# A change to a kernel

A Trainium2 kernel in raw Bass. Each change is traced through the code before it is run; then its result is given, and at the end why.

## The inputs

From the reference program:

~~~python
kernel_name = 'mk_conv_attn_hybrid_d2_conv_nhwc128_r4_d35eea'
~~~

The reference program's inputs, by name, type and shape:

~~~text
x: float32 [16, 32, 32, 32]
L0_conv_bias: float32 [1, 32, 1, 1]
L0_conv_up_filter: float32 [1, 1, 12, 12]
L0_conv_dn_filter: float32 [1, 1, 12, 12]
L1_attn_Wq: float32 [32, 32]
L1_attn_Wk: float32 [32, 32]
L1_attn_Wv: float32 [32, 32]
L1_ffn_gate_w: float32 [16, 32]
L1_ffn_gate_b: float32 [16]
L1_ffn_weight1: float32 [16, 33, 128]
L1_ffn_weight2: float32 [16, 129, 32]
~~~

## The kernel

This version passes the check below. Parts that the changes do not touch are left out, as marked.

~~~python
from contextlib import ExitStack
import numpy as np
import concourse.bass as bass
from concourse import mybir
F32 = mybir.dt.float32
F16 = mybir.dt.float16
BF16 = mybir.dt.bfloat16
ALU = mybir.AluOpType
ACT = mybir.ActivationFunctionType
X = mybir.AxisListType.X
B, H, W, C = 16, 32, 32, 32
S = H * W
P = 128
R = P // C
JW = W // R
BC = H * JW
GB = 4
G = B // GB
KT = S // P
HB = KT // R
TAPS = 12
NS = 7
SPAN = NS + R - 1
AROWS = 2 * NS + 1
TROW = 128
UP_AT, DN_AT = 58, 57
EW = 2 * W + 1
E_ = 16
HID = 128
GE = GB * E_
TOP = 8
SLOT = 1024
BANK = 512
NEG = -1.0e30
SLOPE, GAIN = 0.2, float(np.sqrt(2.0))
EPS = 1e-5
PACK = [[8], [7, 1], [6, 2], [5, 3], [4]]
NU = len(PACK)
def packed(u):
    at, out = 0, []
    for n in PACK[u]:
        out.append((n, at))
        at += n * P
    return out
UCOLS = [sum(p) * P for p in PACK]
UOFF = [sum(UCOLS[:u]) for u in range(NU)]
PCOLS = sum(UCOLS)
PLACE = {KT - n: UOFF[u] + at for u in range(NU) for n, at in packed(u)}
C_ID, C_Q, C_QREP, C_MASK, C_AVG, C_BD, C_BDE, C_HALF, C_SUM, C_COLS = 0, 128, 256, 384, 512, 640, 644, 648, 650, 652
def constants():
# ... lines 51 to 57 left out
    t[:C, C_QREP:C_QREP + P] = np.tile(q, (1, R))
    t[:, C_MASK:C_MASK + P] = np.triu(np.full((P, P), NEG), 1)
    t[:, C_AVG:C_AVG + P] = np.tile(np.eye(C), (R, R)) / R
# ... lines 61 to 63 left out
    t[C - 1::C, C_SUM:C_SUM + 2] = np.kron(np.eye(2), np.ones((2, 1)))
    return t
def schedule():
    ev = [("xT", 0), ("small", 0), ("gn_mean", 0), ("small", 1), ("gn_var", 0), ("small", 2), ("xT", 1), ("normalise", 0),
          ("xT", 2), ("xT", 3), ("dnT", 0), ("gn_mean", 1), ("gn_var", 1), ("normalise", 1)]
    for t in range(-7, B + 6):
        def on(n):
            return 0 <= n < B
        def put(batch, *e):
            if on(batch):
                ev.append(e)
        g5, g6, g7, g8 = ((t - k) // GB if (t - k) % GB == 0 and on(t - k) else None for k in (5, 6, 7, 8))
        if g5 is not None:
            ev += [("proj", g5, 0), ("proj", g5, 1), ("mean", g5)]
        put(t + 1, "score", t + 1, 0)
        put(t, "shift", t)
        if g5 is not None:
            ev.append(("dev", g5))
        if g7 is not None:
            ev += [("logit_exp", g7)]
        put(t + 7, "up", t + 7)
        put(t, "prob", t, 0)
        if g6 is not None:
            ev += [("uT", g6)]
        if g7 is not None:
            ev += [("route", g7)]
        put(t + 1, "score", t + 1, 1)
        put(t, "prob", t, 1)
        put(t, "low", t, 0)
        if g6 is not None:
            ev += [("logits", g6)]
        put(t + 7, "leak", t + 7)
        put(t - 1, "pv", t - 1)
        put(t + 1, "score", t + 1, 2)
        put(t, "prob", t, 2)
        put(t, "low", t, 1)
        if g6 is not None:
            ev += [("logit_max", g6)]
        if g8 is not None:
            ev += [("wT", g8)]
        put(t + 2, "zK", t + 2)
        put(t + 6, "down", t + 6)
        put(t + 1, "score", t + 1, 3)
        put(t, "prob", t, 3)
        put(t, "low", t, 2)
        put(t + 2, "yQ", t + 2)
        if g8 is not None:
            ev += [("pool", g8)]
        put(t + 1, "score", t + 1, 4)
        put(t, "prob", t, 4)
        put(t, "low", t, 3)
        put(t + 2, "zV", t + 2)
        if (t + 3) % GB == 0 and on(t + 3):
            g = (t + 3) // GB
            ev += [("tok", g), ("centred", g)]
        put(t + 1, "minus_max", t + 1)
        put(t, "low", t, 4)
        if (t + 3) % GB == 0 and on(t + 3):
            ev += [("split_z", g)]
            if g + 2 < G:
                ev += [("gn_mean", g + 2), ("gn_var", g + 2), ("normalise", g + 2)]
    ev += [("hidden", 0), ("experts", 0), ("turned", 0)] + [("scatter", g) for g in range(G)]
    return ev
EVENTS = schedule()
ON_A = ("xT", "small", "dnT", "gn_mean", "gn_var", "proj", "score", "uT", "shift", "down", "wT", "pool", "centred", "yQ",
        "experts", "turned", "scatter")
ON_B = ("up", "prob", "logits", "pv", "tok", "zK", "zV", "hidden")
A = {e: n for n, e in enumerate(e for e in EVENTS if e[0] in ON_A)}
BU = {e: n for n, e in enumerate(e for e in EVENTS if e[0] in ON_B)}
def hybrid_kernel(nc, x, bias, up_filter, dn_filter, Wq, Wk, Wv, gate_w, gate_b, weight1, weight2, out):
    def by_token(v):
        return v.rearrange("b h w c -> b (h w) c").rearrange("(g b) (a p r) c -> g p b a (r c)", g=G, a=2, r=R)
    x_tokens, out_tokens = by_token(x), by_token(out)
    cst_dram = nc.inline_tensor(constants(), name="shape_constants").ap()
    tables = nc.dram_tensor("filter_tables", (2, AROWS, TROW), F32, kind="Internal").ap()
    with ExitStack() as ctx:
        def sb(name, shape, dt=F32):
            return ctx.enter_context(nc.sbuf_tensor(name, shape, dt))
        def sem(name):
            return ctx.enter_context(nc.semaphore(name))
        cst = sb("cst", [P, C_COLS])
        ident = cst[:, C_ID:C_ID + P]
        ident_b = sb("ident_b", [P, P], BF16)
        mask_b = sb("mask_b", [P, P], BF16)
        ident_h = sb("ident_h", [P, P], F16)
# ... lines 149 to 160 left out
        UU = sb("UU", [P, SPAN, 2, 2 * W])
        D = sb("D", [P, NS, C])
        DD = sb("DD", [P, SPAN, R, C])
        y = sb("y", [P, 2, R, BC])
        tF = sb("tF", [P, SLOT])
        sq_z = sb("sq_z", [P, SLOT])
        zss = sb("zss", [P, 32])
        zrstd = sb("zrstd", [P, 32])
        z32 = sb("z32", [P, 32, C])
        z4 = sb("z4", [P, 32, 4, C], F16)
        zK = sb("zK", [P, 3, S], F16)
        yQ = sb("yQ", [P, 3, S], F16)
        zV = sb("zV", [P, 3, KT, 2 * C], F16)
        negmax = sb("negmax", [P, 2, KT])
        M4 = sb("M4", [P, KT, 4, C], F16)
        e32 = sb("e32", [P, 2, SLOT])
        Pp = sb("Pp", [P, 2, 2, PCOLS], F16)
        oT = sb("oT", [P, 2, S])
        t2_all = sb("t2_all", [P, G, SLOT])
        uT = sb("uT", [P, S])
# ... lines 181 to 193 left out
        wT = sb("wT", [P, KT, GE])
# ... lines 195 to 206 left out
        BB = sb("BB", [P, 4, C], F16)
# ... lines 208 to 213 left out
        def early_part(rows, at, n, a):
            return early[0:rows, at:at + a * n].rearrange("p (a t) -> p a t", a=a)
        upE = early_part(P, 0, EW, AROWS)
        upD = early_part(P, 1024, 2 * W, AROWS)
        dnE = early_part(C, 2048, 2 * W, AROWS)
        U = early[:, 3072:3072 + NS * P].rearrange("p (m q t) -> p m q t", m=NS, q=2)
# ... lines 220 to 223 left out
        psA = ctx.enter_context(nc.psum_tensor("psA", [P, 2, SLOT], F32))
        psB = ctx.enter_context(nc.psum_tensor("psB", [P, 2, SLOT], F32))
        def slot(e):
            return psA[:, A[e] % 2, :] if e in A else psB[:, BU[e] % 2, :]
# ... lines 228 to 232 left out
        dn_reversed = sem("dn_reversed")
        tables_stored = sem("tables_stored")
        toeplitz_loaded = sem("toeplitz_loaded")
        pads_zero = sem("pads_zero")
        fills_ready = sem("fills_ready")
        power_ready = sem("power_ready")
        masks_ready = sem("masks_ready")
        a_filled, a_drained = sem("a_filled"), sem("a_drained")
        b_filled, b_drained = sem("b_filled"), sem("b_drained")
        U_ready = sem("U_ready")
        UU_ready = sem("UU_ready")
        DD_ready = sem("DD_ready")
        stats_ready = sem("stats_ready")
        g_rstd = sem("g_rstd")
        xn_ready = sem("xn_ready")
        xin_ready = sem("xin_ready")
        y_ready = sem("y_ready")
        z_squared = sem("z_squared")
        z_var, z_rstd = sem("z_var"), sem("z_rstd")
        z_split = sem("z_split")
        z4_ready = sem("z4_ready")
        y_high = sem("y_high")
        max_ready = sem("max_ready")
        low_ready = sem("low_ready")
        t2_mean = sem("t2_mean")
        t2_centred = sem("t2_centred")
        t2_squared = sem("t2_squared")
# ... lines 260 to 265 left out
        result = sem("result")
        stored = sem("stored")
        dve_chain = sem("dve_chain")
        block = ctx.enter_context(nc.Block())
        @block.sync
        def _(sp):
            sp.dma_start(x_all[:, 0, :].rearrange("p (b a n) -> p b a n", b=GB, a=2), x_tokens[0]).then_inc(x_loaded[0], 16)
            sp.dma_start(cst[:, :], cst_dram).then_inc(cst_loaded, 16)
            sp.dma_start(wq_sb[:, :], Wq).then_inc(proj_loaded, 16)
            sp.dma_start(wk_sb[:, :], Wk).then_inc(proj_loaded, 16)
            sp.dma_start(wv_sb[:, :], Wv).then_inc(proj_loaded, 16)
            for b in range(GB):
                sp.dma_start(gw_sb[:, b, :], gate_w).then_inc(proj_loaded, 16)
            for g in range(1, G):
                sp.dma_start(x_all[:, g, :].rearrange("p (b a n) -> p b a n", b=GB, a=2), x_tokens[g]).then_inc(x_loaded[g], 16)
            for b in range(GB):
                sp.dma_start(gb_sb[E_ * b:E_ * b + E_, :], gate_b.rearrange("(e a) -> e a", a=1)).then_inc(proj_loaded, 16)
            sp.wait_ge(a_filled, A["down", B - 1] + 1)
            sp.dma_start(w1_sb, weight1.rearrange("e d h -> d e h")).then_inc(ffn_loaded, 16)
            sp.dma_start(w2_sb, weight2[:, 0:HID, :].rearrange("e h o -> h e o")).then_inc(ffn_loaded, 16)
            sp.dma_start(w2b_sb, weight2[:, HID:HID + 1, :].rearrange("e h o -> h e o")).then_inc(ffn_loaded, 16)
            for g in range(G):
                sp.wait_ge(result, g + 1)
                sp.dma_start(out_tokens[g], x_all[:, g, :].rearrange("p (b a n) -> p b a n", b=GB, a=2)).then_inc(stored, 16)
            sp.wait_ge(stored, 16 * G)
        @block.gpsimd
        def _(pool):
            nc.gpsimd.memset(pads[:, :, :], 0.0).then_inc(pads_zero, 1)
            nc.gpsimd.memset(dnrow[:, :], 0.0).then_inc(pads_zero, 1)
            nc.gpsimd.memset(power[:, :], -0.5).then_inc(power_ready, 1)
            nc.gpsimd.memset(UU[:, :, :, :], 0.0).then_inc(fills_ready, 1)
            nc.gpsimd.memset(DD[:, :, :, :], 0.0).then_inc(fills_ready, 1)
            nc.gpsimd.memset(z32[:, :, :], 1.0).then_inc(fills_ready, 1)
            nc.gpsimd.memset(M4[:, :, :, :], 0.0).then_inc(fills_ready, 1)
            nc.gpsimd.memset(pooled[:, :, :], 1.0).then_inc(fills_ready, 1)
            nc.gpsimd.memset(ones[:, :], 1.0).then_inc(fills_ready, 1)
            pool.wait_ge(power_ready, 1)
            def inverse_root(v, n):
                return nc.gpsimd.tensor_tensor(v, v, power[:, 0:1].broadcast_to([P, n]), ALU.pow)
            def image_input(g):
                pool.wait_ge(xn_ready, g + 1)
                if g == 0:
                    pool.wait_ge(filters_loaded, 48)
                if g >= 2:
                    pool.wait_ge(b_filled, BU["up", GB * (g - 1) - 1] + 1)
                nc.gpsimd.tensor_tensor(xin[:, g % 2, :].rearrange("p (b h j) -> p b h j", b=GB, h=H),
                                        x_all[:, g, :].rearrange("p (b h j) -> p b h j", b=GB, h=H),
                                        biasr[:, :].unsqueeze(1).unsqueeze(3).broadcast_to([P, GB, H, JW]),
                                        ALU.add).then_inc(xin_ready, 1)
            for e in EVENTS:
                name, g = e[0], e[1]
                if name == "gn_var":
                    pool.wait_ge(a_drained, A["gn_var", g] + 1)
                    inverse_root(grstd[:, g, :], GB).then_inc(g_rstd, 1)
                elif name == "normalise":
                    image_input(g)
                elif name == "centred":
                    pool.wait_ge(z_var, g + 1)
                    inverse_root(zrstd[:, :], 32).then_inc(z_rstd, 1)
                elif name == "split_z":
                    pool.wait_ge(z_split, g + 1)
                    nc.gpsimd.tensor_copy(z4[:, :, 2:4, :], z4[:, :, 0:2, :]).then_inc(z4_ready, 1)
                elif name == "mean":
                    pool.wait_ge(t2_mean, g + 1)
                    if g >= 1:
                        pool.wait_ge(a_filled, A["pool", g - 1] + 1)
                    nc.gpsimd.tensor_tensor(u[:, :, :].rearrange("p k (b c) -> p b k c", b=GB),
                                            t2_all[:, g, :].rearrange("p (b k c) -> p b k c", b=GB, k=KT),
                                            nmean[:, :].rearrange("p (b k) -> p b k", b=GB).unsqueeze(3).broadcast_to([P, GB, KT, C]),
                                            ALU.add).then_inc(t2_centred, 1)
                elif name == "dev":
                    v = u[:, :, :].rearrange("p k (b c) -> p (k b) c", c=C)
                    pool.wait_ge(t2_var, g + 1)
                    inverse_root(urstd[:, :], 32).then_inc(t2_rstd, 1)
                    pool.wait_ge(t2_rstd, g + 1)
                    nc.gpsimd.tensor_tensor(v, v, urstd[:, :].unsqueeze(2).broadcast_to([P, 32, C]), ALU.mult).then_inc(u_ready, 1)
        @block.scalar
        def _(act):
# ... lines 344 to 349 left out
            act.dma_start(tables.rearrange("f a t -> a f t"), pads[0:AROWS, :, :]).then_inc(tables_stored, 16)
            act.wait_ge(tables_stored, 16)
            up_src = bass.AP(tensor=tables.tensor, offset=0, ap=[[2, C], [TROW, AROWS], [1, EW]])
            dn_src = bass.AP(tensor=tables.tensor, offset=AROWS * TROW, ap=[[2, C], [TROW, AROWS], [1, 2 * W]])
            for b in range(R):
                act.dma_start(upE[C * b:C * b + C, :, :], up_src).then_inc(toeplitz_loaded, 16)
            act.dma_start(dnE[:, :, :], dn_src).then_inc(toeplitz_loaded, 16)
            for e in EVENTS:
                name, n = e[0], e[1]
                if e in BU:
                    act.wait_ge(b_filled, BU[e] + 1)
                if name == "up":
                    if n >= 2:
                        act.wait_ge(a_filled, A["down", n - 2] + 1)
                    nc.scalar.activation(y[:, n % 2, :, :].rearrange("p t n -> p (t n)"), slot(e), ACT.Copy).then_inc(b_drained, 1)
                elif name == "tok":
                    nc.scalar.activation(t2_all[:, n, :], slot(e), ACT.Copy).then_inc(b_drained, 1)
                elif name == "centred":
                    act.wait_ge(a_filled, A[e] + 1)
                    if n >= 1:
                        act.wait_ge(z_var, n)
                    nc.scalar.activation(sq_z[:, :], slot(e), ACT.Square).then_inc(z_squared, 1)
                elif name == "zK":
                    src = slot(e).bitcast(F16)[:, 0:S].rearrange("p (a r q) -> p a r q", a=2, r=R)
                    nc.scalar.activation(zK[:, n % 3, :].rearrange("p (a q r) -> p a r q", a=2, r=R), src,
                                         ACT.Copy).then_inc(b_drained, 1)
                elif name == "zV":
                    nc.scalar.activation(zV[:, n % 3, :, :].rearrange("p k d -> p (k d)"), slot(e).bitcast(F16)[:, 0:KT * 2 * C],
                                         ACT.Copy).then_inc(b_drained, 1)
                elif name == "yQ":
                    act.wait_ge(a_filled, A[e] + 1)
                    nc.scalar.activation(yQ[:, n % 3, :], slot(e), ACT.Copy).then_inc(y_high, 1)
                elif name == "prob":
                    m = NU * n + e[2]
                    if m >= 2:
                        act.wait_ge(low_ready, m - 1)
                    N = UCOLS[e[2]]
                    nc.scalar.activation(e32[:, m % 2, 0:N], slot(e)[:, 0:N], ACT.Exp)
                    nc.scalar.activation(Pp[:, n % 2, 0, UOFF[e[2]]:UOFF[e[2]] + N], slot(e)[:, 0:N], ACT.Exp).then_inc(b_drained, 1)
                elif name == "pv":
                    nc.scalar.activation(oT[64 * (n % 2):64 * (n % 2) + 64, n // 2 % 2, :], slot(e)[0:64, :],
                                         ACT.Copy).then_inc(b_drained, 1)
                elif name == "mean":
                    act.wait_ge(t2_centred, n + 1)
# ... lines 394 to 404 left out
        def _(dve):
            chained = [0]
            def link(ins):
                chained[0] += 1
                ins.then_inc(dve_chain, 1)
                dve.wait_ge(dve_chain, chained[0])
            def blocks(n, m, like, first=C_BD):
                return cst[0:like, first:first + n].unsqueeze(2).broadcast_to([like, n, m])
            dve.wait_ge(filters_loaded, 48)
            nc.vector.tensor_copy(pads[:, 1, DN_AT:DN_AT + TAPS], dnrow[:, ::-1]).then_inc(dn_reversed, 1)
            dve.wait_ge(cst_loaded, 16)
            nc.vector.tensor_copy(ident_b[:, :], ident).then_inc(masks_ready, 1)
            nc.vector.tensor_copy(mask_b[:, :], cst[:, C_MASK:C_MASK + P]).then_inc(masks_ready, 1)
            nc.vector.tensor_copy(ident_h[:, :], ident).then_inc(masks_ready, 1)
            for e in EVENTS:
                name, n = e[0], e[1]
                if e in A and name not in ("centred", "yQ"):
                    dve.wait_ge(a_filled, A[e] + 1)
                s = slot(e) if e in A else None
                if name == "xT":
                    nc.vector.tensor_copy(xF_all[:, n, :], s).then_inc(a_drained, 1)
                    dve.wait_ge(a_drained, A[e] + 1)
                    for b in range(GB):
                        link(nc.vector.bn_stats(stats[:, :], xF_all[:, n, BC * b:BC * b + BC]))
# ... lines 429 to 439 left out
                elif name == "normalise":
# ... lines 441 to 443 left out
                        ins = nc.vector.tensor_scalar(x_all[:, n, r], xF_all[:, n, r], gmean[:, n, b:b + 1], grstd[:, n, b:b + 1],
                                                      ALU.subtract, ALU.mult)
                    ins.then_inc(xn_ready, 1)
                    if n == 0:
                        dve.wait_ge(toeplitz_loaded, 16 * 5)
                        link(nc.vector.tensor_tensor(upD, upE[:, :, 0:2 * W], upE[:, :, 1:2 * W + 1], ALU.add))
                        nc.vector.tensor_tensor(U[:, :, 0, :], upD[:, 1:2 * NS:2, :], upD[:, 2:2 * NS + 1:2, :], ALU.add).then_inc(U_ready, 1)
                        nc.vector.tensor_tensor(U[:, :, 1, :], upD[:, 0:2 * NS - 1:2, :], upD[:, 1:2 * NS:2, :], ALU.add).then_inc(U_ready, 1)
                        dve.wait_ge(U_ready, 2)
                        dve.wait_ge(fills_ready, 6)
                        for r in range(R):
                            q = slice(C * r, C * r + C)
                            nc.vector.tensor_copy(UU[q, R - 1 - r:R - 1 - r + NS, :, :], U[q, :, :, :]).then_inc(UU_ready, 1)
                elif name == "small" and n == 0:
                    link(nc.vector.tensor_copy(wvT[:, :], s[0:C, 0:C]))
                    link(nc.vector.tensor_copy(A_sb[:, :], s[0:C, P:P + C]))
                    nc.vector.tensor_tensor(gateT[:, :, :], s[:, BANK:BANK + E_].unsqueeze(1).broadcast_to([P, GB, E_]),
                                            blocks(GB, E_, P), ALU.mult).then_inc(a_drained, 1)
                elif name == "small" and n == 1:
                    link(nc.vector.tensor_copy(T1[:, :, :], s[0:C, 0:C].unsqueeze(1).broadcast_to([C, R, C])))
# ... lines 464 to 473 left out
                    for r in range(R):
                        ins = nc.vector.tensor_copy(DD[:, r:r + NS, r, :], D[:, :, :])
                    ins.then_inc(a_drained, 1)
                elif name == "leak":
                    v = y[:, n % 2, :, :].rearrange("p t n -> p (t n)")
                    dve.wait_ge(b_drained, BU["up", n] + 1)
                    nc.vector.scalar_tensor_tensor(out=v, in0=v, scalar=SLOPE, in1=v, op0=ALU.mult, op1=ALU.max).then_inc(y_ready, 1)
                elif name == "down":
                    b = n % GB
                    nc.vector.scalar_tensor_tensor(out=tF[:, BC * b:BC * b + BC], in0=s[:, 0:BC], scalar=GAIN,
                                                   in1=xF_all[:, n // GB, BC * b:BC * b + BC], op0=ALU.mult, op1=ALU.add).then_inc(a_drained, 1)
                elif name == "centred":
                    dve.wait_ge(z_squared, n + 1)
                    link(nc.vector.tensor_reduce(zss[:, :], sq_z[:, :].rearrange("p (n c) -> p n c", c=C), X, ALU.add))
                    nc.vector.tensor_scalar(zrstd[:, :], zss[:, :], 1.0 / C, EPS, ALU.mult, ALU.add).then_inc(z_var, 1)
                elif name == "split_z":
                    s = slot(("centred", n)).rearrange("p (n c) -> p n c", c=C)
                    dve.wait_ge(z_rstd, n + 1)
                    if n >= 1:
                        dve.wait_ge(b_filled, BU["zK", GB * n - 1] + 1)
                    nc.vector.tensor_tensor(z32[:, :, 0:C - 1], s[:, :, 0:C - 1],
                                            zrstd[:, :].unsqueeze(2).broadcast_to([P, 32, C - 1]), ALU.mult).then_inc(a_drained, 1)
                    dve.wait_ge(a_drained, A["centred", n] + 1)
                    link(nc.vector.tensor_copy(z4[:, :, 0, :], z32[:, :, :]))
                    nc.vector.tensor_tensor(z4[:, :, 1, :], z32[:, :, :], z4[:, :, 0, :], ALU.subtract).then_inc(z_split, 1)
                elif name == "yQ":
                    dve.wait_ge(y_high, n + 1)
                    v = yQ[2 * C:P, n % 3, :]
                    nc.vector.tensor_tensor(v, s[2 * C:P, :], v, ALU.subtract).then_inc(a_drained, 1)
                elif name == "score":
                    for k, (m, at) in enumerate(packed(e[2])):
                        ins = nc.vector.tensor_reduce(negmax[:, n % 2, m - 1:m], s[:, at:at + P * m], X, ALU.max, negate=True)
                    ins.then_inc(a_drained, 1)
                elif name == "minus_max":
                    dve.wait_ge(a_drained, A["score", n, NU - 1] + 1)
                    v = negmax[:, n % 2, :].unsqueeze(2).broadcast_to([P, KT, 2])
                    link(nc.vector.tensor_copy(M4[:, :, 0:2, C - 1], v))
                    nc.vector.tensor_tensor(M4[:, :, 2:4, C - 1], v, M4[:, :, 0:2, C - 1], ALU.subtract).then_inc(max_ready, 1)
                elif name == "shift":
                    v = yQ[:, n % 3, :]
                    nc.vector.tensor_tensor(v, v, s.bitcast(F16)[:, 0:S], ALU.add).then_inc(a_drained, 1)
                elif name == "low":
                    m, N, o = NU * n + e[2], UCOLS[e[2]], UOFF[e[2]]
                    dve.wait_ge(b_drained, BU["prob", n, e[2]] + 1)
                    nc.vector.tensor_tensor(Pp[:, n % 2, 1, o:o + N], e32[:, m % 2, 0:N], Pp[:, n % 2, 0, o:o + N],
                                            ALU.subtract).then_inc(low_ready, 1)
                elif name == "proj":
                    sv = s.rearrange("p (k d) -> p k d", k=KT)
                    av = att[:, :].rearrange("p (b k c) -> p k b c", b=GB, k=KT)[:, :, 2 * e[2]:2 * e[2] + 2, :]
                    link(nc.vector.reciprocal(rsum[:, e[2], :, :], sv[:, :, 2 * C:2 * C + 2]))
                    nc.vector.tensor_tensor(av, sv[:, :, 0:2 * C].rearrange("p k (b c) -> p k b c", b=2),
                                            rsum[:, e[2], :, :].unsqueeze(3).broadcast_to([P, KT, 2, C]), ALU.mult).then_inc(a_drained, 1)
                elif name == "mean":
                    dve.wait_ge(a_drained, A["proj", n, 1] + 1)
                    dve.wait_ge(b_drained, BU["tok", n] + 1)
                    link(nc.vector.tensor_tensor(t2_all[:, n, :], t2_all[:, n, :], att[:, :], ALU.add))
                    link(nc.vector.tensor_reduce(nmean[:, :], t2_all[:, n, :].rearrange("p (n c) -> p n c", c=C), X, ALU.add))
                    nc.vector.tensor_scalar(nmean[:, :], nmean[:, :], -1.0 / C, None, ALU.mult).then_inc(t2_mean, 1)
                elif name == "dev":
                    dve.wait_ge(t2_squared, n + 1)
# ... lines 534 to 567 left out
        def _(pe):
            def by_tile(v):
                w = v.rearrange("p (a q r) -> p a r q", a=2, r=R)
                return lambda k: w[:, k // R, k % R, :]
            def turn(s, src, idn, n=P):
                for k in range(KT):
                    ins = nc.tensor.transpose(s[:, n * k:n * k + n], src(k), idn)
                return ins
            def within(v, shift):
                return v.rearrange("p (h j) -> p h j", j=JW)[:, :, max(0, shift):JW + min(0, shift)]
            def convolve(out_cols, matrices):
                for i, (m, v, shift) in enumerate(sorted(matrices, key=lambda a: a[2] != 0)):
                    ins = nc.tensor.matmul(within(out_cols, -shift), m, within(v, shift), start=i == 0, stop=i == len(matrices) - 1)
                return ins
            def pieces(first, last):
                cuts = [first] + [c for c in (BANK,) if first < c < last] + [last]
                return list(zip(cuts, cuts[1:]))
            pe.wait_ge(cst_loaded, 16)
            for e in EVENTS:
# ... lines 587 to 613 left out
                elif name == "small":
                    pe.wait_ge(a_drained, A["small", 1] + 1)
                    ins = nc.tensor.matmul(s[:, 0:C], T1[:, :, :], cst[0:C, C_Q:C_Q + C], start=True, stop=True)
                elif name == "dnT":
                    pe.wait_ge(toeplitz_loaded, 16 * 5)
                    rows = dnE.rearrange("p a t -> p (a t)")
                    for m in range(NS):
                        ins = nc.tensor.matmul(s[:, C * m:C * m + C], rows[:, 2 * W * (2 * m + 1):2 * W * (2 * m + 3)], ident[0:C, 0:C],
# ... lines 622 to 631 left out
                elif name == "down":
                    pe.wait_ge(y_ready, n + 1)
                    if n == 0:
                        pe.wait_ge(a_drained, A["dnT", 0] + 1)
                    ins = convolve(s[:, 0:BC], [(DD[:, R * k + t + 3, :, :], y[:, n % 2, t, :], k) for k in (-1, 0, 1)
                                                for t in range(R) if 0 <= R * k + t + 3 < SPAN])
                elif name == "tok":
                    pe.wait_ge(a_drained, A["down", GB * n + GB - 1] + 1)
                    ins = turn(s, lambda k: tF[:, P * k:P * k + P], ident)
                elif name == "centred":
                    for k in range(KT):
                        ins = nc.tensor.matmul(s[:, P * k:P * k + P], tF[:, P * k:P * k + P], cst[:, C_Q:C_Q + P], start=True, stop=True)
                elif name == "zK":
                    pe.wait_ge(z4_ready, n // GB + 1)
                    if n == 0:
                        pe.wait_ge(masks_ready, 3)
                    ins = turn(s.bitcast(F16), lambda k: z4[:, KT * (n % GB) + k, :, :], ident_h[:, :])
                elif name == "zV":
                    ins = turn(s.bitcast(F16), lambda k: zK[0:2 * C, n % 3, P * k:P * k + P], ident_h[0:2 * C, 0:2 * C], 2 * C)
                elif name == "yQ":
                    pe.wait_ge(b_drained, BU["zK", n] + 1)
                    if n == 0:
                        pe.wait_ge(a_drained, A["small", 2] + 1)
# ... lines 655 to 678 left out
                            if diagonal:
                                ins = nc.tensor.matmul(s[:, lo:lo + P], mask_b[:, :], ident_b[:, :], start=False, stop=True)
                elif name == "pv":
                    pe.wait_ge(low_ready, NU * (n + 1))
                    pe.wait_ge(b_drained, BU["zV", n] + 1)
                    for i in range(2):
                        last = R * (i + 1) - 1
                        for j in range(last + 1):
                            q = max(P * j, BANK * i)
                            N = BANK * (i + 1) - q
# ... lines 689 to 734 left out
_INS = ['x', 'L0_conv_bias', 'L0_conv_up_filter', 'L0_conv_dn_filter', 'L1_attn_Wq', 'L1_attn_Wk', 'L1_attn_Wv',
        'L1_ffn_gate_w', 'L1_ffn_gate_b', 'L1_ffn_weight1', 'L1_ffn_weight2']
_OUTS = [((16, 32, 32, 32), 'float32')]
def kernel(**inputs):
# ... lines 739 to 744 left out
    for name in _INS:
        a = _np.ascontiguousarray(inputs[name])
        arrays[f"in_{name}_dram"] = a
        args.append(nc.dram_tensor(f"in_{name}_dram", a.shape, _mybir.dt.from_np(a.dtype), kind="ExternalInput").ap())
    for i, (shape, dtype) in enumerate(_OUTS):
        dt = _mybir.dt.from_np(_np.dtype(dtype))
        args.append(nc.dram_tensor(f"out_{i}_dram", shape, dt, kind="ExternalOutput").ap())
# ... lines 752 to 755 left out
~~~

## The check

Each version is built for the chip and then run in the instruction-level simulator with its race detector on. The run must end, and the outputs must be finite and agree with the reference within bounds. A version can fail by a data race, a semaphore race, a deadlock, NaN or inf, wrong values, a read of memory that it has not written, or a refusal by the build. The simulator fills memory that was never written with NaN and refuses most reads of bytes that still belong to an earlier tile. The race detector takes semaphore waits and drains, with what follows from them, as order. Queue order serves between TensorE's matmuls and transposes, except in the row-tile case below; on another engine it does not order a compute instruction's write after an earlier compute instruction's read, whatever the distance. It also counts as data races, when nothing orders them, two engines on one PSUM bank and 32-partition quadrant, reads included; two matmuls from different row tiles of one tiling mode into one bank and quadrant; and two Pool instructions in which different Q7 cores both read or both write the same 16 partitions, the cores being counted from each operand's start partition. A wait on an engine's compute instruction covers its earlier compute instructions. Most reads of SBUF or PSUM bytes last written under another tensor's name are refused, padding included.

## Change 1, to the kernel above

~~~diff
--- before.py
+++ after.py
@@ -29,6 +29,7 @@
 HID = 128
 GE = GB * E_
 TOP = 8
+POOL_LOW = (1, 3)
 SLOT = 1024
 BANK = 512
 NEG = -1.0e30
@@ -64,9 +65,9 @@
     t[C - 1::C, C_SUM:C_SUM + 2] = np.kron(np.eye(2), np.ones((2, 1)))
     return t
 def schedule():
-    ev = [("xT", 0), ("small", 0), ("gn_mean", 0), ("small", 1), ("gn_var", 0), ("small", 2), ("xT", 1), ("normalise", 0),
-          ("xT", 2), ("xT", 3), ("dnT", 0), ("gn_mean", 1), ("gn_var", 1), ("normalise", 1)]
-    for t in range(-7, B + 6):
+    ev = [("xT", 0), ("gn_mean", 0), ("gn_var", 0), ("normalise", 0), ("image", 0), ("UU", 0), ("small", 0), ("xT", 1), ("small", 1), ("xT", 2),
+          ("small", 2), ("dnT", 0)]
+    for t in range(-4, B + 6):
         def on(n):
             return 0 <= n < B
         def put(batch, *e):
@@ -77,51 +78,55 @@
             ev += [("proj", g5, 0), ("proj", g5, 1), ("mean", g5)]
         put(t + 1, "score", t + 1, 0)
         put(t, "shift", t)
+        put(t + 2, "split_z", t + 2)
         if g5 is not None:
             ev.append(("dev", g5))
         if g7 is not None:
             ev += [("logit_exp", g7)]
-        put(t + 7, "up", t + 7)
+        put(t + 4, "up", t + 4)
+        if t == -4:
+            ev += [("gn_mean", 1), ("gn_var", 1), ("normalise", 1), ("image", 1)]
+        if t == -3:
+            ev += [("xT", 3), ("gn_mean", 2), ("gn_var", 2), ("normalise", 2)]
+        if t == -2:
+            ev += [("gn_mean", 3), ("gn_var", 3), ("normalise", 3)]
+        put(t + 4, "leak", t + 4)
         put(t, "prob", t, 0)
         if g6 is not None:
             ev += [("uT", g6)]
         if g7 is not None:
             ev += [("route", g7)]
         put(t + 1, "score", t + 1, 1)
+        put(t, "low", t, 0)
         put(t, "prob", t, 1)
-        put(t, "low", t, 0)
+        put(t, "low", t, 1)
         if g6 is not None:
             ev += [("logits", g6)]
-        put(t + 7, "leak", t + 7)
         put(t - 1, "pv", t - 1)
         put(t + 1, "score", t + 1, 2)
         put(t, "prob", t, 2)
-        put(t, "low", t, 1)
+        put(t, "low", t, 2)
         if g6 is not None:
             ev += [("logit_max", g6)]
         if g8 is not None:
             ev += [("wT", g8)]
         put(t + 2, "zK", t + 2)
-        put(t + 6, "down", t + 6)
+        put(t + 3, "down", t + 3)
         put(t + 1, "score", t + 1, 3)
         put(t, "prob", t, 3)
-        put(t, "low", t, 2)
+        put(t, "low", t, 3)
         put(t + 2, "yQ", t + 2)
         if g8 is not None:
             ev += [("pool", g8)]
         put(t + 1, "score", t + 1, 4)
+        put(t + 1, "minus_max", t + 1)
         put(t, "prob", t, 4)
-        put(t, "low", t, 3)
+        put(t, "low", t, 4)
         put(t + 2, "zV", t + 2)
-        if (t + 3) % GB == 0 and on(t + 3):
-            g = (t + 3) // GB
-            ev += [("tok", g), ("centred", g)]
-        put(t + 1, "minus_max", t + 1)
-        put(t, "low", t, 4)
-        if (t + 3) % GB == 0 and on(t + 3):
-            ev += [("split_z", g)]
-            if g + 2 < G:
-                ev += [("gn_mean", g + 2), ("gn_var", g + 2), ("normalise", g + 2)]
+        put(t + 3, "tok", t + 3)
+        put(t + 3, "centred", t + 3)
+        if t in (0, 4):
+            ev.append(("image", t // GB + 2))
     ev += [("hidden", 0), ("experts", 0), ("turned", 0)] + [("scatter", g) for g in range(G)]
     return ev
 EVENTS = schedule()
@@ -162,18 +167,19 @@
         D = sb("D", [P, NS, C])
         DD = sb("DD", [P, SPAN, R, C])
         y = sb("y", [P, 2, R, BC])
+        leaked = sb("leaked", [P, SLOT])
         tF = sb("tF", [P, SLOT])
-        sq_z = sb("sq_z", [P, SLOT])
-        zss = sb("zss", [P, 32])
-        zrstd = sb("zrstd", [P, 32])
-        z32 = sb("z32", [P, 32, C])
-        z4 = sb("z4", [P, 32, 4, C], F16)
+        sq_z = sb("sq_z", [P, BC])
+        zss = sb("zss", [P, KT])
+        zrstd = sb("zrstd", [P, KT])
+        z32 = sb("z32", [P, KT, C])
+        z4 = sb("z4", [P, 2, KT, 4, C], F16)
         zK = sb("zK", [P, 3, S], F16)
         yQ = sb("yQ", [P, 3, S], F16)
         zV = sb("zV", [P, 3, KT, 2 * C], F16)
         negmax = sb("negmax", [P, 2, KT])
         M4 = sb("M4", [P, KT, 4, C], F16)
-        e32 = sb("e32", [P, 2, SLOT])
+        e32 = sb("e32", [P, 3, SLOT])
         Pp = sb("Pp", [P, 2, 2, PCOLS], F16)
         oT = sb("oT", [P, 2, S])
         t2_all = sb("t2_all", [P, G, SLOT])
@@ -233,6 +239,7 @@
         dn_reversed = sem("dn_reversed")
         tables_stored = sem("tables_stored")
         toeplitz_loaded = sem("toeplitz_loaded")
+        dn_toeplitz_loaded = sem("dn_toeplitz_loaded")
         pads_zero = sem("pads_zero")
         fills_ready = sem("fills_ready")
         power_ready = sem("power_ready")
@@ -246,14 +253,14 @@
         g_rstd = sem("g_rstd")
         xn_ready = sem("xn_ready")
         xin_ready = sem("xin_ready")
-        y_ready = sem("y_ready")
+        y_leaked, y_ready = sem("y_leaked"), sem("y_ready")
         z_squared = sem("z_squared")
         z_var, z_rstd = sem("z_var"), sem("z_rstd")
         z_split = sem("z_split")
         z4_ready = sem("z4_ready")
         y_high = sem("y_high")
         max_ready = sem("max_ready")
-        low_ready = sem("low_ready")
+        low_by_dve, low_by_pool = sem("low_by_dve"), sem("low_by_pool")
         t2_mean = sem("t2_mean")
         t2_centred = sem("t2_centred")
         t2_squared = sem("t2_squared")
@@ -266,6 +273,14 @@
         result = sem("result")
         stored = sem("stored")
         dve_chain = sem("dve_chain")
+        def low_part(queue, engine, n, i):
+            N, o = UCOLS[i], UOFF[i]
+            queue.wait_ge(b_drained, BU["prob", n, i] + 1)
+            return engine.tensor_tensor(Pp[:, n % 2, 1, o:o + N], e32[:, (NU * n + i) % 3, 0:N], Pp[:, n % 2, 0, o:o + N], ALU.subtract)
+        def low_count(n, i):
+            by_pool = i in POOL_LOW
+            mine = [j for j in range(NU) if (j in POOL_LOW) == by_pool]
+            return (low_by_pool if by_pool else low_by_dve), len(mine) * n + mine.index(i) + 1
         block = ctx.enter_context(nc.Block())
         @block.sync
         def _(sp):
@@ -276,6 +291,7 @@
             sp.dma_start(wv_sb[:, :], Wv).then_inc(proj_loaded, 16)
             for b in range(GB):
                 sp.dma_start(gw_sb[:, b, :], gate_w).then_inc(proj_loaded, 16)
+            sp.wait_ge(toeplitz_loaded, 16 * R)
             for g in range(1, G):
                 sp.dma_start(x_all[:, g, :].rearrange("p (b a n) -> p b a n", b=GB, a=2), x_tokens[g]).then_inc(x_loaded[g], 16)
             for b in range(GB):
@@ -317,14 +333,22 @@
                 if name == "gn_var":
                     pool.wait_ge(a_drained, A["gn_var", g] + 1)
                     inverse_root(grstd[:, g, :], GB).then_inc(g_rstd, 1)
-                elif name == "normalise":
+                elif name == "image":
                     image_input(g)
+                elif name == "leak":
+                    v = y[:, g % 2, :, :].rearrange("p t n -> p (t n)")
+                    pool.wait_ge(b_drained, BU["up", g] + 1)
+                    nc.gpsimd.tensor_scalar(leaked[:, :], v, SLOPE, None, ALU.mult).then_inc(y_leaked, 1)
+                    pool.wait_ge(y_leaked, g + 1)
+                    nc.gpsimd.tensor_tensor(v, v, leaked[:, :], ALU.max).then_inc(y_ready, 1)
+                elif name == "low" and e[2] in POOL_LOW:
+                    low_part(pool, nc.gpsimd, g, e[2]).then_inc(low_by_pool, 1)
                 elif name == "centred":
                     pool.wait_ge(z_var, g + 1)
-                    inverse_root(zrstd[:, :], 32).then_inc(z_rstd, 1)
+                    inverse_root(zrstd[:, :], KT).then_inc(z_rstd, 1)
                 elif name == "split_z":
                     pool.wait_ge(z_split, g + 1)
-                    nc.gpsimd.tensor_copy(z4[:, :, 2:4, :], z4[:, :, 0:2, :]).then_inc(z4_ready, 1)
+                    nc.gpsimd.tensor_copy(z4[:, g % 2, :, 2:4, :], z4[:, g % 2, :, 0:2, :]).then_inc(z4_ready, 1)
                 elif name == "mean":
                     pool.wait_ge(t2_mean, g + 1)
                     if g >= 1:
@@ -353,7 +377,7 @@
             dn_src = bass.AP(tensor=tables.tensor, offset=AROWS * TROW, ap=[[2, C], [TROW, AROWS], [1, 2 * W]])
             for b in range(R):
                 act.dma_start(upE[C * b:C * b + C, :, :], up_src).then_inc(toeplitz_loaded, 16)
-            act.dma_start(dnE[:, :, :], dn_src).then_inc(toeplitz_loaded, 16)
+            act.dma_start(dnE[:, :, :], dn_src).then_inc(dn_toeplitz_loaded, 16)
             for e in EVENTS:
                 name, n = e[0], e[1]
                 if e in BU:
@@ -363,12 +387,12 @@
                         act.wait_ge(a_filled, A["down", n - 2] + 1)
                     nc.scalar.activation(y[:, n % 2, :, :].rearrange("p t n -> p (t n)"), slot(e), ACT.Copy).then_inc(b_drained, 1)
                 elif name == "tok":
-                    nc.scalar.activation(t2_all[:, n, :], slot(e), ACT.Copy).then_inc(b_drained, 1)
+                    nc.scalar.activation(t2_all[:, n // GB, BC * (n % GB):BC * (n % GB) + BC], slot(e)[:, 0:BC], ACT.Copy).then_inc(b_drained, 1)
                 elif name == "centred":
                     act.wait_ge(a_filled, A[e] + 1)
                     if n >= 1:
                         act.wait_ge(z_var, n)
-                    nc.scalar.activation(sq_z[:, :], slot(e), ACT.Square).then_inc(z_squared, 1)
+                    nc.scalar.activation(sq_z[:, :], slot(e)[:, 0:BC], ACT.Square).then_inc(z_squared, 1)
                 elif name == "zK":
                     src = slot(e).bitcast(F16)[:, 0:S].rearrange("p (a r q) -> p a r q", a=2, r=R)
                     nc.scalar.activation(zK[:, n % 3, :].rearrange("p (a q r) -> p a r q", a=2, r=R), src,
@@ -381,10 +405,10 @@
                     nc.scalar.activation(yQ[:, n % 3, :], slot(e), ACT.Copy).then_inc(y_high, 1)
                 elif name == "prob":
                     m = NU * n + e[2]
-                    if m >= 2:
-                        act.wait_ge(low_ready, m - 1)
+                    if m >= 3:
+                        act.wait_ge(*low_count((m - 3) // NU, (m - 3) % NU))
                     N = UCOLS[e[2]]
-                    nc.scalar.activation(e32[:, m % 2, 0:N], slot(e)[:, 0:N], ACT.Exp)
+                    nc.scalar.activation(e32[:, m % 3, 0:N], slot(e)[:, 0:N], ACT.Exp)
                     nc.scalar.activation(Pp[:, n % 2, 0, UOFF[e[2]]:UOFF[e[2]] + N], slot(e)[:, 0:N], ACT.Exp).then_inc(b_drained, 1)
                 elif name == "pv":
                     nc.scalar.activation(oT[64 * (n % 2):64 * (n % 2) + 64, n // 2 % 2, :], slot(e)[0:64, :],
@@ -444,16 +468,16 @@
                         ins = nc.vector.tensor_scalar(x_all[:, n, r], xF_all[:, n, r], gmean[:, n, b:b + 1], grstd[:, n, b:b + 1],
                                                       ALU.subtract, ALU.mult)
                     ins.then_inc(xn_ready, 1)
-                    if n == 0:
-                        dve.wait_ge(toeplitz_loaded, 16 * 5)
-                        link(nc.vector.tensor_tensor(upD, upE[:, :, 0:2 * W], upE[:, :, 1:2 * W + 1], ALU.add))
-                        nc.vector.tensor_tensor(U[:, :, 0, :], upD[:, 1:2 * NS:2, :], upD[:, 2:2 * NS + 1:2, :], ALU.add).then_inc(U_ready, 1)
-                        nc.vector.tensor_tensor(U[:, :, 1, :], upD[:, 0:2 * NS - 1:2, :], upD[:, 1:2 * NS:2, :], ALU.add).then_inc(U_ready, 1)
-                        dve.wait_ge(U_ready, 2)
-                        dve.wait_ge(fills_ready, 6)
-                        for r in range(R):
-                            q = slice(C * r, C * r + C)
-                            nc.vector.tensor_copy(UU[q, R - 1 - r:R - 1 - r + NS, :, :], U[q, :, :, :]).then_inc(UU_ready, 1)
+                elif name == "UU":
+                    dve.wait_ge(toeplitz_loaded, 16 * R)
+                    link(nc.vector.tensor_tensor(upD, upE[:, :, 0:2 * W], upE[:, :, 1:2 * W + 1], ALU.add))
+                    nc.vector.tensor_tensor(U[:, :, 0, :], upD[:, 1:2 * NS:2, :], upD[:, 2:2 * NS + 1:2, :], ALU.add).then_inc(U_ready, 1)
+                    nc.vector.tensor_tensor(U[:, :, 1, :], upD[:, 0:2 * NS - 1:2, :], upD[:, 1:2 * NS:2, :], ALU.add).then_inc(U_ready, 1)
+                    dve.wait_ge(U_ready, 2)
+                    dve.wait_ge(fills_ready, 6)
+                    for r in range(R):
+                        q = slice(C * r, C * r + C)
+                        nc.vector.tensor_copy(UU[q, R - 1 - r:R - 1 - r + NS, :, :], U[q, :, :, :]).then_inc(UU_ready, 1)
                 elif name == "small" and n == 0:
                     link(nc.vector.tensor_copy(wvT[:, :], s[0:C, 0:C]))
                     link(nc.vector.tensor_copy(A_sb[:, :], s[0:C, P:P + C]))
@@ -474,10 +498,6 @@
                     for r in range(R):
                         ins = nc.vector.tensor_copy(DD[:, r:r + NS, r, :], D[:, :, :])
                     ins.then_inc(a_drained, 1)
-                elif name == "leak":
-                    v = y[:, n % 2, :, :].rearrange("p t n -> p (t n)")
-                    dve.wait_ge(b_drained, BU["up", n] + 1)
-                    nc.vector.scalar_tensor_tensor(out=v, in0=v, scalar=SLOPE, in1=v, op0=ALU.mult, op1=ALU.max).then_inc(y_ready, 1)
                 elif name == "down":
                     b = n % GB
                     nc.vector.scalar_tensor_tensor(out=tF[:, BC * b:BC * b + BC], in0=s[:, 0:BC], scalar=GAIN,
@@ -487,15 +507,15 @@
                     link(nc.vector.tensor_reduce(zss[:, :], sq_z[:, :].rearrange("p (n c) -> p n c", c=C), X, ALU.add))
                     nc.vector.tensor_scalar(zrstd[:, :], zss[:, :], 1.0 / C, EPS, ALU.mult, ALU.add).then_inc(z_var, 1)
                 elif name == "split_z":
-                    s = slot(("centred", n)).rearrange("p (n c) -> p n c", c=C)
+                    s = slot(("centred", n))[:, 0:BC].rearrange("p (n c) -> p n c", c=C)
                     dve.wait_ge(z_rstd, n + 1)
-                    if n >= 1:
-                        dve.wait_ge(b_filled, BU["zK", GB * n - 1] + 1)
+                    if n >= 2:
+                        dve.wait_ge(b_filled, BU["zK", n - 2] + 1)
                     nc.vector.tensor_tensor(z32[:, :, 0:C - 1], s[:, :, 0:C - 1],
-                                            zrstd[:, :].unsqueeze(2).broadcast_to([P, 32, C - 1]), ALU.mult).then_inc(a_drained, 1)
+                                            zrstd[:, :].unsqueeze(2).broadcast_to([P, KT, C - 1]), ALU.mult).then_inc(a_drained, 1)
                     dve.wait_ge(a_drained, A["centred", n] + 1)
-                    link(nc.vector.tensor_copy(z4[:, :, 0, :], z32[:, :, :]))
-                    nc.vector.tensor_tensor(z4[:, :, 1, :], z32[:, :, :], z4[:, :, 0, :], ALU.subtract).then_inc(z_split, 1)
+                    link(nc.vector.tensor_copy(z4[:, n % 2, :, 0, :], z32[:, :, :]))
+                    nc.vector.tensor_tensor(z4[:, n % 2, :, 1, :], z32[:, :, :], z4[:, n % 2, :, 0, :], ALU.subtract).then_inc(z_split, 1)
                 elif name == "yQ":
                     dve.wait_ge(y_high, n + 1)
                     v = yQ[2 * C:P, n % 3, :]
@@ -512,11 +532,8 @@
                 elif name == "shift":
                     v = yQ[:, n % 3, :]
                     nc.vector.tensor_tensor(v, v, s.bitcast(F16)[:, 0:S], ALU.add).then_inc(a_drained, 1)
-                elif name == "low":
-                    m, N, o = NU * n + e[2], UCOLS[e[2]], UOFF[e[2]]
-                    dve.wait_ge(b_drained, BU["prob", n, e[2]] + 1)
-                    nc.vector.tensor_tensor(Pp[:, n % 2, 1, o:o + N], e32[:, m % 2, 0:N], Pp[:, n % 2, 0, o:o + N],
-                                            ALU.subtract).then_inc(low_ready, 1)
+                elif name == "low" and e[2] not in POOL_LOW:
+                    low_part(dve, nc.vector, n, e[2]).then_inc(low_by_dve, 1)
                 elif name == "proj":
                     sv = s.rearrange("p (k d) -> p k d", k=KT)
                     av = att[:, :].rearrange("p (b k c) -> p k b c", b=GB, k=KT)[:, :, 2 * e[2]:2 * e[2] + 2, :]
@@ -525,7 +542,7 @@
                                             rsum[:, e[2], :, :].unsqueeze(3).broadcast_to([P, KT, 2, C]), ALU.mult).then_inc(a_drained, 1)
                 elif name == "mean":
                     dve.wait_ge(a_drained, A["proj", n, 1] + 1)
-                    dve.wait_ge(b_drained, BU["tok", n] + 1)
+                    dve.wait_ge(b_drained, BU["tok", GB * n + GB - 1] + 1)
                     link(nc.vector.tensor_tensor(t2_all[:, n, :], t2_all[:, n, :], att[:, :], ALU.add))
                     link(nc.vector.tensor_reduce(nmean[:, :], t2_all[:, n, :].rearrange("p (n c) -> p n c", c=C), X, ALU.add))
                     nc.vector.tensor_scalar(nmean[:, :], nmean[:, :], -1.0 / C, None, ALU.mult).then_inc(t2_mean, 1)
@@ -579,6 +596,9 @@
                 for i, (m, v, shift) in enumerate(sorted(matrices, key=lambda a: a[2] != 0)):
                     ins = nc.tensor.matmul(within(out_cols, -shift), m, within(v, shift), start=i == 0, stop=i == len(matrices) - 1)
                 return ins
+            def image_cols(n, k):
+                at = BC * (n % GB) + P * k
+                return tF[:, at:at + P]
             def pieces(first, last):
                 cuts = [first] + [c for c in (BANK,) if first < c < last] + [last]
                 return list(zip(cuts, cuts[1:]))
@@ -615,7 +635,7 @@
                     pe.wait_ge(a_drained, A["small", 1] + 1)
                     ins = nc.tensor.matmul(s[:, 0:C], T1[:, :, :], cst[0:C, C_Q:C_Q + C], start=True, stop=True)
                 elif name == "dnT":
-                    pe.wait_ge(toeplitz_loaded, 16 * 5)
+                    pe.wait_ge(dn_toeplitz_loaded, 16)
                     rows = dnE.rearrange("p a t -> p (a t)")
                     for m in range(NS):
                         ins = nc.tensor.matmul(s[:, C * m:C * m + C], rows[:, 2 * W * (2 * m + 1):2 * W * (2 * m + 3)], ident[0:C, 0:C],
@@ -636,16 +656,18 @@
                     ins = convolve(s[:, 0:BC], [(DD[:, R * k + t + 3, :, :], y[:, n % 2, t, :], k) for k in (-1, 0, 1)
                                                 for t in range(R) if 0 <= R * k + t + 3 < SPAN])
                 elif name == "tok":
-                    pe.wait_ge(a_drained, A["down", GB * n + GB - 1] + 1)
-                    ins = turn(s, lambda k: tF[:, P * k:P * k + P], ident)
+                    pe.wait_ge(a_drained, A["down", n] + 1)
+                    for k in range(HB):
+                        ins = nc.tensor.transpose(s[:, P * k:P * k + P], image_cols(n, k), ident)
                 elif name == "centred":
-                    for k in range(KT):
-                        ins = nc.tensor.matmul(s[:, P * k:P * k + P], tF[:, P * k:P * k + P], cst[:, C_Q:C_Q + P], start=True, stop=True)
+                    pe.wait_ge(a_drained, A["down", n] + 1)
+                    for k in range(HB):
+                        ins = nc.tensor.matmul(s[:, P * k:P * k + P], image_cols(n, k), cst[:, C_Q:C_Q + P], start=True, stop=True)
                 elif name == "zK":
-                    pe.wait_ge(z4_ready, n // GB + 1)
+                    pe.wait_ge(z4_ready, n + 1)
                     if n == 0:
                         pe.wait_ge(masks_ready, 3)
-                    ins = turn(s.bitcast(F16), lambda k: z4[:, KT * (n % GB) + k, :, :], ident_h[:, :])
+                    ins = turn(s.bitcast(F16), lambda k: z4[:, n % 2, k, :, :], ident_h[:, :])
                 elif name == "zV":
                     ins = turn(s.bitcast(F16), lambda k: zK[0:2 * C, n % 3, P * k:P * k + P], ident_h[0:2 * C, 0:2 * C], 2 * C)
                 elif name == "yQ":
@@ -679,7 +701,8 @@
                             if diagonal:
                                 ins = nc.tensor.matmul(s[:, lo:lo + P], mask_b[:, :], ident_b[:, :], start=False, stop=True)
                 elif name == "pv":
-                    pe.wait_ge(low_ready, NU * (n + 1))
+                    pe.wait_ge(low_by_dve, (NU - len(POOL_LOW)) * (n + 1))
+                    pe.wait_ge(low_by_pool, len(POOL_LOW) * (n + 1))
                     pe.wait_ge(b_drained, BU["zV", n] + 1)
                     for i in range(2):
                         last = R * (i + 1) - 1
~~~

### Trace

1. The hunks in order.
- `POOL_LOW = (1, 3)` is new.
- `schedule()`: the prologue is reordered, t starts at -4, "image" and "UU" become events, "leak" and "low" move, and "tok", "centred" and "split_z" become per image. "split_z" n is placed one iteration after "centred" n.
- Buffers: `leaked` is new. `sq_z`, `zss`, `zrstd` and `z32` shrink. `z4` gets two halves and `e32` three.
- Semaphores: `dn_toeplitz_loaded`, `y_leaked`, `low_by_dve` and `low_by_pool`.
- Helpers: `low_part`, `low_count`.
- sync: a wait on `toeplitz_loaded` precedes the later x loads.
- Pool: image input, two-instruction leak, low parts 1 and 3, and root and copy on the smaller tiles.
- Scalar: dnE load semaphore, tok and centred at 256 columns, `e32` modulo 3.
- Vector: UU split out, leak removed, split_z per image, low for parts 0, 2 and 4, and the mean wait.
- Tensor: `image_cols`, the dnT wait, tok, centred and zK per image, and two waits in pv.

2. Space. BC = 32·8 = 256 and KT = 8. `leaked` adds 4096 bytes and `e32` adds 4096. `sq_z` gives back 3072, `z32` 3072, `z4` 4096, and `zss` with `zrstd` 192. The net is -2240 bytes, so space closes.

3. Setup loads. Four up loads of 16 give `toeplitz_loaded` = 64 = 16·R, which matches both waits. dnE has its own semaphore at 16, and dnT waits for 16. The sync queue waits for 64 before loading x groups 1 to 3. The scalar loads that produce it come before its event loop and need no group 1 data in the printed lines. No cycle is visible.

4. Low parts. For n = 0 the DVE counts are i=0→1, i=2→2, i=4→3, and the Pool counts are i=1→1, i=3→2. `prob` m=3 waits for low (0,0), DVE count 1. m=4 waits for (0,1), Pool count 1. m=5 waits for (0,2), DVE count 2. At m=79 the wait is for m=76, which is (15,1), Pool count 31. The three `e32` slots therefore match the lag of three. `pv` waits for 3(n+1) and 2(n+1), which covers all five parts. The low operands are SBUF only, so GpSimd may take them. This closes.

5. tF reuse. `down` n+4 rewrites the columns that `tok` n and `centred` n read. The DVE waits for `a_filled` of down n+4, a later TensorE instruction, and that covers the reads. Each new PE wait on `A["down", n] + 1` covers the DVE write. The 256-column slices hold two 128-column blocks, matching HB = 2. Closed.

6. `z4` reuse. `split_z` n writes half n % 2 after `b_filled` of zK n-2, so the old reader of that half is done. `z4_ready` counts n+1 per image. The Pool copy fills columns 2:4 of the same half. Closed by that wait.

7. The new leak on Pool. For image g the code waits `b_drained` for up g, writes `leaked` by `tensor_scalar`, waits `y_leaked` g+1, then `tensor_tensor(v, v, leaked, max)` reads `leaked` and increments `y_ready`. The read after the write is ordered. Is the write of leak 1 ordered after the read of leak 0? `leaked` has a single buffer.
- The only wait directly before leak 1's write is `b_drained` for up 1.
- Up 1 on the scalar queue has n < 2, so it takes no wait on `down`.
- The first consumer of `y_ready` is down 0. Iteration -4 emits up 0 and leak 0. Iteration -3 emits up 1, the group 2 norm events and leak 1, and only afterwards down 0.
- The Pool waits between the leaks are `a_drained` for gn_var 2 and nothing that names `y_ready`. The PE fills behind that wait precede down 0 in queue order.
Nothing waits on completion of leak 0's max before leak 1 overwrites `leaked`. In the middle, leak n+1 also precedes down n, so the same gap recurs. The check does not accept Pool queue order for a write after an earlier read. This is a data race.

8. split_z and the counting semaphore `a_drained`. The convention is that the drain of event e brings the count to A[e]+1, which requires drains in index order. In the old schedule no ON_A event stood between "centred" and "split_z". The new order is run here.
- n=0: centred 0 ends iteration -3. In iteration -2 the events score(-1) and shift(-2) are off, so split_z 0 is the next drain. Correct.
- n=1: centred 1 has index i and ends iteration -2. Iteration -1 emits `score 0,0` at index i+1, and then split_z 1. The DVE drains the score first, which brings the count from i to i+1. Split_z then writes `z32` with its own increment, to i+2. Its guard `dve.wait_ge(a_drained, A["centred", n] + 1)` asks for i+1, already met by the score.
The next instruction, `tensor_copy(z4[...], z32)`, reads what the `tensor_tensor` just wrote, with no effective wait. The Trainium skill, in its VectorE page, states that the drain between DVE instructions does not make a same-engine read after write safe. This is a second data race, on `z32`.

9. The PSUM slot in the same place. Score (0,1) has index i+2, the same slot as centred 1. The PE's slot-reuse wait is partly left out (lines 587 to 613). If it uses the counting convention it is met by the score drain too, and the PE could overwrite the slot that split_z 1 reads. The exact line is unseen and the verdict does not need it.

10. Could a deadlock come first? At t=5 two proj events (i+1, i+2) precede split_z 7. The DVE's drain of proj 0 supplies a count, so a counting wait does not hang. Pool's `zrstd` roots follow DVE's `z_var` from the same event, and DVE's `z_rstd` wait follows Pool's centred event. No printed cycle appears.

11. Weighing. Space, low counts, tF, z4 and the loads close. Two faults stand on printed lines, both unordered accesses: `leaked` rewritten in leak 1, and `z32` read behind an already satisfied wait in split_z 1. Both are built into the order of events, so they hold on every schedule, and they precede any effect on values. The forecast is a reported data race, with `leaked` or `z32` named first.

Verdict before the run: it fails with a data race (chance of passing: 3 in 100).

### Result

The version was refused by the build.

~~~text
AssertionError: tensor_tensor on nc.gpsimd: max with in0 dt.float32, in1 dt.float32 and out dt.float32 has no Pool-engine datapath: with a floating-point out the Pool engine runs only pow, or add, subtract and mult on floating-point inputs (neuron-cc: NCC_IBIR766 "the Pool engine only supports pow/add/subtract/mult for float TensorTensor", or NCC_IXCG966 / NCC_IXCG083 when in0 is a 32- or 64-bit integer); use nc.vector.tensor_tensor
  line 775, in kernel: hybrid_kernel(nc, *args)
  line 307, in hybrid_kernel: @block.gpsimd
  line 343, in _: nc.gpsimd.tensor_tensor(v, v, leaked[:, :], ALU.max).then_inc(y_ready, 1)
~~~

## Trying a fix

The build rejects `nc.gpsimd.tensor_tensor(v, v, leaked[:, :], ALU.max)`, line 343, reached from the Pool block: float32 in0, in1 and out have no max datapath there. Moving "leak" to Pool brought it in. Vector can take the max; Pool keeps the multiply by SLOPE, and the printed Pool `tensor_tensor` calls use only pow, add, subtract and mult. Trace step 7's gap on `leaked` needs a Pool wait on `y_ready`.

Behind it stands steps 8 and 9's fault. From n = 2, with centred n at index i, score (n-1, 0) and shift n-2 take i+1 and i+2 before split_z n. Shift uses centred's slot, so Vector reads replaced data. A wait alone would deadlock Vector; split_z must directly follow centred, restoring the meaning of `a_drained`.

~~~diff
--- before.py
+++ after.py
@@ -79,5 +79,4 @@
         put(t + 1, "score", t + 1, 0)
         put(t, "shift", t)
-        put(t + 2, "split_z", t + 2)
         if g5 is not None:
             ev.append(("dev", g5))
@@ -126,4 +125,5 @@
         put(t + 3, "tok", t + 3)
         put(t + 3, "centred", t + 3)
+        put(t + 3, "split_z", t + 3)
         if t in (0, 4):
             ev.append(("image", t // GB + 2))
@@ -339,7 +339,7 @@
                     v = y[:, g % 2, :, :].rearrange("p t n -> p (t n)")
                     pool.wait_ge(b_drained, BU["up", g] + 1)
+                    if g >= 1:
+                        pool.wait_ge(y_ready, g)
                     nc.gpsimd.tensor_scalar(leaked[:, :], v, SLOPE, None, ALU.mult).then_inc(y_leaked, 1)
-                    pool.wait_ge(y_leaked, g + 1)
-                    nc.gpsimd.tensor_tensor(v, v, leaked[:, :], ALU.max).then_inc(y_ready, 1)
                 elif name == "low" and e[2] in POOL_LOW:
                     low_part(pool, nc.gpsimd, g, e[2]).then_inc(low_by_pool, 1)
@@ -533,4 +533,8 @@
                     v = yQ[:, n % 3, :]
                     nc.vector.tensor_tensor(v, v, s.bitcast(F16)[:, 0:S], ALU.add).then_inc(a_drained, 1)
+                elif name == "leak":
+                    v = y[:, n % 2, :, :].rearrange("p t n -> p (t n)")
+                    dve.wait_ge(y_leaked, n + 1)
+                    nc.vector.tensor_tensor(v, v, leaked[:, :], ALU.max).then_inc(y_ready, 1)
                 elif name == "low" and e[2] not in POOL_LOW:
                     low_part(dve, nc.vector, n, e[2]).then_inc(low_by_dve, 1)
~~~

The max runs on Vector after `y_leaked`, and Pool rewrites `leaked` only after the previous `y_ready`. Each of these waits names an earlier event or the producer within the same event, so no cycle appears. With split_z next to centred, drains follow index order and both slots stay valid; the link in the next centred covers the single `z32`. Space is unchanged. The remaining risk is the group-norm reordering and the left-out lines, which the build refusal kept from running. Chance of passing: 77 in 100.

The patched version passed the check.

The run confirms that the four edits together pass the check; it was not run on a chip. The patch cures the fault, but returns the max to Vector and gives up the distance between centred and split_z. Neither that move nor the `y_ready` wait was tested alone. "From n = 2" is too wide: for 7, 11 and 15, proj events take i+1 and i+2. "must directly follow" is too strong: preceding the next `ON_A` event suffices. "needs a Pool wait on `y_ready`" is too strong as well once the max is on Vector. Before leak 1, Pool's `a_drained` wait for "gn_var" 2 counts the drain of "xT" 3, which follows leak 0's max on the DVE queue. Before each later leak n, its `z_var` wait for "centred" n-2 covers the max of leak n-1 in the same way. By the printed lines (not run) the added wait is redundant.

## Why change 1 failed

`v` is a view of `y`, and `leaked` is its own tile; both come from `sb` with its default `F32`. The rule comes from the message's list of Pool operations, and it is asserted while the call is traced, before any semaphore or schedule is examined. Before the change one `nc.vector.scalar_tensor_tensor` with `op1=ALU.max` did this work on the Vector engine, to which the Pool rule does not apply.

On a chip. The build refuses this version, so no program exists and nothing reaches a chip.

The trace in hindsight. Step 7 walked through the max on Pool asking only about order. Step 4 had checked Pool operands by memory, never by operation; the printed call shows engine and operation, and the default of `sb` gives the dtype.

Step 7's race between leak 0 and leak 1 stands on the printed lines (not run), but "the same gap recurs" is false. Before leak 2, Pool's root for "centred" 0 follows leak 1, the DVE's split_z 0 waits for `z_rstd`, and Pool waits for `z_split`. Each later leak n has the same chain through "centred" n-2 and "split_z" n-2.

Step 10 is false. At t=5, "mean" 0 waits for `A["proj", n, 1] + 1`. With centred 7 at index i that is i+3, yet the two proj drains bring the count only to i+2. Split_z 7, which holds the missing increment, comes later on the same DVE queue: a deadlock by the printed lines (not run).

Step 8's `z32` fault is likewise not run, since the build refused the version first. The patched version puts split_z before every later drain, which removes this race and that deadlock together; its pass does not show either fault alone. Step 11's forecast of a reported data race is false, and its count of two faults leaves out the refused call and the deadlock.

To carry over. When elementwise work moves from the Vector engine to Pool, check each operation with its dtypes against what Pool runs before tracing order. When a drain moves later than other drains that feed one counting semaphore, recount every wait whose count falls among them, on the draining queue too, including a wait that comes right after the moved drain.
